# A change to a kernel

A Trainium2 kernel in raw Bass. Each change is traced through the code before it is run; then its result is given, and at the end why.

## The inputs

From the reference program:

~~~python
kernel_name = 'mk_xattn_seq_d4_seqx_r4_974c2d'
~~~

The reference program's inputs, by name, type and shape:

~~~text
x: float32 [4, 1024, 256]
ctx_1024: float32 [4, 77, 256]
mask_1x1xSxS_bk0: bool [1, 1, 1024, 1024]
L0_xattn_sa_wq: float32 [256, 256]
L0_xattn_sa_bq: float32 [256]
L0_xattn_sa_wk: float32 [256, 256]
L0_xattn_sa_bk: float32 [256]
L0_xattn_sa_wv: float32 [256, 256]
L0_xattn_sa_bv: float32 [256]
L0_xattn_sa_wo: float32 [256, 256]
L0_xattn_sa_bo: float32 [256]
L0_xattn_ca_wq: float32 [256, 256]
L0_xattn_ca_bq: float32 [256]
L0_xattn_ca_wk: float32 [256, 256]
L0_xattn_ca_bk: float32 [256]
L0_xattn_ca_wv: float32 [256, 256]
L0_xattn_ca_bv: float32 [256]
L0_xattn_ca_wo: float32 [256, 256]
L0_xattn_ca_bo: float32 [256]
L0_xattn_ff_w1: float32 [256, 1024]
L0_xattn_ff_b1: float32 [1024]
L0_xattn_ff_w2: float32 [1024, 256]
L0_xattn_ff_b2: float32 [256]
L0_xattn_ln1_g: float32 [256]
L0_xattn_ln1_b: float32 [256]
L0_xattn_ln2_g: float32 [256]
L0_xattn_ln2_b: float32 [256]
L0_xattn_ln3_g: float32 [256]
L0_xattn_ln3_b: float32 [256]
L1_xattn_Wq: float32 [3, 256, 256]
L1_xattn_bq: float32 [3, 256]
L1_xattn_Wk: float32 [3, 256, 256]
L1_xattn_bk: float32 [3, 256]
L1_xattn_Wv: float32 [3, 256, 256]
L1_xattn_bv: float32 [3, 256]
L1_xattn_gamma: float32 [3, 256]
L1_xattn_beta: float32 [3, 256]
L1_xattn_Wff: float32 [3, 256, 256]
L1_xattn_bff: float32 [3, 256]
L2_xattn_Wq: float32 [256, 256]
L2_xattn_bq: float32 [256]
L2_xattn_Wk: float32 [256, 256]
L2_xattn_bk: float32 [256]
L2_xattn_Wv: float32 [256, 256]
L2_xattn_bv: float32 [256]
L2_xattn_Wo: float32 [256, 256]
L2_xattn_bo: float32 [256]
L2_xattn_gamma: float32 [256]
L2_xattn_beta: float32 [256]
L3_xattn_Wq: float32 [256, 256]
L3_xattn_bq: float32 [256]
L3_xattn_Wk: float32 [256, 256]
L3_xattn_bk: float32 [256]
L3_xattn_Wv: float32 [256, 256]
L3_xattn_bv: float32 [256]
L3_xattn_ln_gamma: float32 [256]
L3_xattn_ln_beta: float32 [256]
~~~

## The kernel

This version passes the check below. Parts that the changes do not touch are left out, as marked.

~~~python
from contextlib import ExitStack
import concourse.bass as bass
from concourse import mybir
F32 = mybir.dt.float32
F32R = mybir.dt.float32r
BF16 = mybir.dt.bfloat16
U8 = mybir.dt.uint8
I32 = mybir.dt.int32
ALU = mybir.AluOpType
ACT = mybir.ActivationFunctionType
AX = mybir.AxisListType
P = 128
B, T, D = 4, 1024, 256
C = 77
TILES = T // P
HALF = 512
FH = D // P
FF = 4 * D
BIG = 1e30
LOWEST = -1e29
NEG = -4294967295.0
PAD = 64
RING = [0, 1, 2, 3, 6]
KM, ACC, DEN = 0, 6, 7
QM_RING = {16: [4, 5, 7], 64: [4, 5]}
SETS = 3
LEAD = {16: 5, 64: 3}
PAIR = {16: 2, 64: 1}
STACK_DMAS = {16: 4, 64: 4}
PBUFS = 6
class Attention:
    def __init__(self, number, dh, own, relu, masked, scale):
        self.number, self.dh, self.own, self.relu, self.masked, self.scale = number, dh, own, relu, masked, scale
        self.keyed = relu
        self.heads = D // dh
ATTENTIONS = [Attention(0, 16, True, False, True, 0.25), Attention(1, 16, False, False, False, 0.25),
# ... lines 37 to 39 left out
UNIT = FH * D
PHASE_UNITS = [4, 4, 8, 4, 4, 4, 4, 3]
PHASE_AT = [sum(PHASE_UNITS[:i]) * UNIT for i in range(8)]
ROWS = 4
LN_COL = [0, 2, 4]
FF_COL = 6
QK_COL = 10
VECTORS = QK_COL + 2 * len(ATTENTIONS)
class Counts:
    def __init__(self):
        self.job = self.act = self.dve = self.kq = 0
        self.slot = self.exp = self.turn = 0
        self.qm = self.m = self.placed = 0
        self.joined = self.keys = 0
        self.pv = self.acc = 0
        self.ln = self.xn = self.x = self.xb = 0
        self.bd = self.ms = self.pads = self.sums = 0
        self.stacked = (0,) * SETS
        self.phase = 0
class Step:
    def __init__(self, n, kind, a=None, by=None, bank=0, reuse=None, free=None, first=False, last=False,
                 g=0, c=0, hl=0, half=0, pair=0, head=0, t=0, tile=0, f=0, side="", source="", scaled=None,
                 part=0, row=0, into="", eps=None, own=False, buf=0, units=None):
        self.kind, self.a, self.by, self.bank, self.reuse, self.free = kind, a, by, bank, reuse, free
        self.first, self.last, self.g, self.c, self.hl, self.half, self.pair = first, last, g, c, hl, half, pair
        self.head, self.t, self.tile, self.f, self.side, self.source, self.scaled = head, t, tile, f, side, source, scaled
        self.part, self.row, self.into, self.eps, self.own, self.buf, self.units = part, row, into, eps, own, buf, units
        self.job, self.act, self.dve, self.kq, self.slot, self.exp = n.job, n.act, n.dve, n.kq, n.slot, n.exp
        self.turn, self.qm, self.m, self.placed, self.pv, self.acc = n.turn, n.qm, n.m, n.placed, n.pv, n.acc
        self.ln, self.xn, self.x, self.xb, self.bd, self.ms = n.ln, n.xn, n.x, n.xb, n.bd, n.ms
        self.pads, self.sums, self.stacked, self.phase, self.joined, self.keys = n.pads, n.sums, n.stacked, n.phase, n.joined, n.keys
        self.pv_before = 0
def schedule():
# ... lines 73 to 76 left out
    def put(kind, **place):
        steps.append(Step(n, kind, **place))
    def job(kind, by, **kw):
        n.job += 1
        n.act += by == "act"
        n.dve += by in ("dve", "both")
        n.kq += by == "both"
        jobs[n.job] = (n.act, n.dve)
        put(kind, by=by, bank=RING[(n.job - 1) % len(RING)], reuse=jobs.get(n.job - len(RING), (0, 0)), **kw)
    def turn_in(source, scaled=None, xn=0):
        for half in range(2):
            for f in range(FH):
                job("to_features", "act", source=source, scaled=scaled, half=half, f=f)
    def norm(kind, eps):
        n.ln += 1
        put("norm", into=kind, eps=eps)
        n.xn += TILES * (kind == "features")
        n.x += TILES * (kind == "x")
    def take_slot():
        n.slot += 1
        return slots.get(n.slot - 2, (0, 0))
    def attend(a):
        if not a.own:
            prepare_context(a)
        put("begin_attention", a=a)
        if a.own:
            n.pads += 1
            put("pads", a=a)
        if not a.relu and a.number < 6:
            n.xb += 1
            put("bias_x", row=1)
        if a.own:
            self_attention(a)
        elif a.dh == 16:
            cross_attention_16(a)
        else:
            cross_attention_64(a)
        put("end_attention", a=a)
    def km(a, **kw):
        free = take_slot()
        n.exp += 1
        slots[n.slot] = (n.exp, n.turn)
        put("km", a=a, free=free, buf=(n.exp - 1) % PBUFS, **kw)
    def pv(a, last, units, **kw):
        n.pv += 1
        n.acc += last
        for u in units:
            pv_of_exp[u] = n.pv
        put("pv", a=a, last=last, units=units, **kw)
    def turn(a, **kw):
        if a.own or a.dh == 64:
            free = take_slot()
            n.turn += 1
            slots[n.slot] = (n.exp, n.turn)
            put("turn", a=a, free=(*free, 0), bank=KM + 2 * ((n.slot - 1) % 2), **kw)
        else:
            used, place = take_qm_bank(a)
            n.turn += 1
            used.append((0, 0, n.turn))
            put("turn", a=a, **place, **kw)
    def take_qm_bank(a):
        if a not in qm_banks:
            qm_banks.clear()
            qm_banks[a] = []
        used, ring = qm_banks[a], QM_RING[a.dh]
        return used, dict(bank=ring[len(used) % len(ring)],
                          free=used[-len(ring)] if len(used) >= len(ring) else (0, 0, 0))
    def qm(a, **kw):
        used, place = take_qm_bank(a)
        n.qm += 1
        used.append((n.qm, 0, 0))
        put("qm", a=a, **place, **kw)
    def m(a, **kw):
        used, place = take_qm_bank(a)
        n.m += 1
        used.append((0, n.m, 0))
        put("m", a=a, **place, **kw)
        if a.own:
            n.placed += 16 * PAIR[a.dh]
    qm_banks = {}
    def stack(a, g):
        dmas = 16 * PAIR[a.dh] * (STACK_DMAS[a.dh] if a.own else 2)
        n.stacked = tuple(c + dmas * (i == g % SETS) for i, c in enumerate(n.stacked))
        put("stack", a=a, g=g)
    pv_of_exp = {}
    def kq(a, side, f, half):
        job("project_kq", "both", a=a, side=side, f=f, half=half)
    def v(a, t):
        job("project_v", "dve", a=a, t=t)
    def self_attention(a):
        per = PAIR[a.dh]
        groups = a.heads // per
        units = TILES * per
        for half in range(2):
            kq(a, "k", 0, half)
        for half in range(2):
# ... lines 173 to 176 left out
        exp0 = n.exp
        maxima = iter([(g, i) for g in range(groups) for i in range(units)])
        def take_maxima(tiles=1):
            for _ in range(tiles):
                g, i = next(maxima, (0, None))
                if i is not None:
                    for half in range(2):
                        qm(a, g=g, tile=i, half=half)
                    if i == units - 1:
                        n.joined += 1
                        put("join", a=a, g=g)
# ... lines 188 to 217 left out
        turn(a, g=groups - 1)
    def prepare_context(a):
        n.pads += 1
        put("pads", a=a)
        for f in range(FH):
            kq(a, "k", f, 0)
        v(a, 0)
        n.bd += 1
        put("spread_keys", a=a)
        if a.dh == 16:
            n.keys += 16 * 2 * a.heads
            put("stack_keys", a=a)
# ... lines 230 to 237 left out
        def rows(g):
            n.stacked = tuple(c + 32 * (i == g % SETS) for i, c in enumerate(n.stacked))
            put("rows", a=a, g=g)
# ... lines 241 to 265 left out
        turn(a, g=groups - 2)
        pv(a, True, [n.exp - 1, n.exp], g=groups - 1, c=0)
        turn(a, g=groups - 1)
    def cross_attention_64(a):
# ... lines 270 to 278 left out
        m(a, half=0)
# ... lines 280 to 282 left out
        for half in range(2):
            for g in range(a.heads // group):
# ... lines 285 to 292 left out
                pv(a, True, units, half=half, g=g)
# ... lines 294 to 297 left out
        turn(a, **pending)
    def phase(number):
        n.phase = number
        put("phase")
    def next_phase():
        put("phase_end")
    put("load")
    job("to_features_ctx", "act")
    for p in range(2):
        phase(p)
        norm("features", 1e-5)
        turn_in("xn", LN_COL[p])
        attend(ATTENTIONS[p])
        turn_in("attended")
        for t in range(TILES):
            job("add_projected", "dve", t=t)
        next_phase()
    phase(2)
    norm("features", 1e-5)
    turn_in("xn", LN_COL[2])
# ... lines 318 to 320 left out
        for half in range(2):
            job("hidden", "act", f=f, half=half)
    for t in range(TILES):
        job("add_hidden", "dve", t=t)
    next_phase()
    for p in range(3, 6):
        phase(p)
        n.sums += 1
        put("sums", own=p > 3)
        if p > 3:
            job("key_row", "act", part=0)
            job("key_row", "act", part=1)
        turn_in("x")
        attend(ATTENTIONS[p - 1])
        n.x += 1
        put("add_attended")
        norm("x", None)
        turn_in("x")
        for t in range(TILES):
            job("leaky", "dve", t=t)
        next_phase()
    phase(6)
    turn_in("x")
    attend(ATTENTIONS[5])
    turn_in("attended")
    for t in range(TILES):
        job("add_projected", "dve", t=t)
    norm("x", 1e-5)
    next_phase()
    phase(7)
    turn_in("x")
    attend(ATTENTIONS[6])
    n.x += 1
    put("add_attended")
    norm("x", 1e-6)
    next_phase()
    put("store")
# ... lines 358 to 361 left out
def attention_stack(nc, x, ctx_in, mask, mask_t, weights, rows, vectors, out):
# ... lines 363 to 367 left out
    with ctx:
        def sb(name, shape, dt=F32):
            return ctx.enter_context(nc.sbuf_tensor(name, shape, dt))
        def sem(name):
            cleared_each_batch.append(ctx.enter_context(nc.semaphore(name)))
            return cleared_each_batch[-1]
        cleared_each_batch = []
        X = sb("X", [P, TILES, D])
        XN = sb("XN", [P, TILES, D])
        HT = sb("HT", [P, FH, T])
        QK = sb("QK", [P, 4, FH, T], F32R)
        VP = sb("VP", [P, 4096 + PBUFS * T])
        STACK = sb("STACK", [P, 4 * SETS, T], F32R)
        MASK_Q = sb("MASK_Q", [P, TILES, T], BF16)
        MASK_K = sb("MASK_K", [P, TILES, T], BF16)
        W = [sb("W_even", [P, 8 * UNIT]), sb("W_odd", [P, 4 * UNIT])]
        R = [sb("R_even", [P, ROWS, D]), sb("R_odd", [P, ROWS, D])]
        KEY_ROW = sb("KEY_ROW", [P, T], BF16)
        CT = sb("CT", [P, FH, C])
        COL = sb("COL", [P, FH, VECTORS])
        ACCS = sb("ACCS", [P, 2, HALF])
        CX = ACCS[0:C, 0, 0:D]
        TMP = sb("TMP", [P, HALF])
        VEC = TMP[0:VECTORS, 0:D]
# ... lines 392 to 397 left out
        half_power = sb("half_power", [P, 2, TILES])
        stats = sb("stats", [P, TILES, 6])
        mv = sb("mv", [P, TILES, 2])
        var = sb("var", [P, TILES])
        rstd = sb("rstd", [P, TILES])
        M = sb("M", [P, 2, 2, 16])
        MJ = sb("MJ", [P, 2, 16])
        MC = sb("MC", [P, P])
        MT = sb("MT", [P, 2, P], F32R)
        MTC = TMP[:, 0:P]
        REC = sb("REC", [P, 16])
        SUM = sb("SUM", [P, 16])
        rowsum = sb("rowsum", [P, TILES])
# ... lines 411 to 418 left out
        PS = ctx.enter_context(nc.psum_tensor("PS", [P, 8, HALF], F32))
        V = VP[:, 0:4096]
        V16 = V.rearrange("p (c h e) -> p c h e", h=16, e=32)
        V64 = VP[:, 0:TILES * D].rearrange("p (c n) -> p c n", c=TILES)
        PR = VP[:, 4096:4096 + PBUFS * T].rearrange("p (u n) -> p u n", u=PBUFS)
        HID = VP[:, 0:FF // P * T].rearrange("p (f n) -> p f n", f=FF // P)
        WORDS = VP[:, 0:2 * TILES * T // 4].bitcast(I32).rearrange("p (a t n) -> p a t n", a=2, t=TILES)
        RAW = VP[:, 0:2 * TILES * T // 4].bitcast(U8).rearrange("p (a t n) -> p a t n", a=2, t=TILES)
        def spread(a, i, f):
            if a.dh == 16:
                return STACK[:, 4 + 2 * f, 0:8 * C].rearrange("p (h k) -> p h k", h=8)
            return KBD[:, i, f, 0:2, :]
        def stacked_keys(head):
            return STACK[:, 2 * (head // 8), head % 8 * C:(head % 8 + 1) * C]
        KBD = STACK[:, 0:4, :].rearrange("p a n -> p (a n)")[:, 0:4 * 8 * C].rearrange(
            "p (a f h k) -> p a f h k", a=2, f=FH, h=8)
        MS = STACK[:, 4, :].rearrange("p (a n) -> p a n", a=2)
        OF_HEAD = STACK[:, 5, 0:4 * C].rearrange("p (h k) -> p h k", h=4)
        DUMP = TMP[:, :].bitcast(BF16)
        loaded = sem("loaded")
        weights_in = [sem("weights_even"), sem("weights_odd")]
        job_filled = sem("job_filled")
        act_emptied = sem("act_emptied")
        dve_emptied = sem("dve_emptied")
        hi_written = sem("hi_written")
        xn_ready = sem("xn_ready")
        x_ready = sem("x_ready")
        var_ready = sem("var_ready")
        rstd_ready = sem("rstd_ready")
# ... lines 448 to 462 left out
        attended = sem("attended")
# ... lines 464 to 470 left out
        pool_chain = sem("pool_chain")
        stored = sem("stored")
        constants = ctx.enter_context(nc.semaphore("constants"))
        set_up = ctx.enter_context(nc.semaphore("set_up"))
        masks_in = ctx.enter_context(nc.semaphore("masks_in"))
        vectors_in = ctx.enter_context(nc.semaphore("vectors_in"))
        vectors_turned = ctx.enter_context(nc.semaphore("vectors_turned"))
        ended = ctx.enter_context(nc.semaphore("ended"))
        cleared = ctx.enter_context(nc.semaphore("cleared"))
        CONSTANTS = 1
        block = ctx.enter_context(nc.Block())
        def w(s, unit, k, lo, hi):
            base = unit * UNIT + k * D
            return W[s.phase % 2][:, base + lo:base + hi]
        def copy_of(s, group):
            return group % 2 if s.a.dh == 16 else 0
        def wait_weights(engine, s):
            engine.wait_ge(weights_in[s.phase % 2], 32 * (s.phase // 2 + 1))
        def r(s, row, parts=P):
            return R[s.phase % 2][0:parts, row, :]
        @block.sync
        def _(sp):
# ... lines 493 to 495 left out
            with nc.sync.Fori(0, B) as b:
                def load_weights(phase):
                    lo, size = PHASE_AT[phase], PHASE_UNITS[phase] * UNIT
                    sp.dma_start(W[phase % 2][:, 0:size], weights[:, lo:lo + size])\
                        .then_inc(weights_in[phase % 2], 16)
                    sp.dma_start(R[phase % 2][:, :, :], rows[phase:phase + 1].to_broadcast([P, ROWS, D]))\
                        .then_inc(weights_in[phase % 2], 16)
                for s in steps:
                    if s.kind == "phase_end" and s.phase + 2 < 8:
                        sp.wait_ge(phase_done, s.phase + 1)
                        load_weights(s.phase + 2)
                    elif s.kind == "load":
                        sp.dma_start(X[:, :, :], x[b].rearrange("(t p) d -> p t d", p=P)).then_inc(loaded, 16)
                        sp.dma_start(CX[:, :], ctx_in[b]).then_inc(loaded, 16)
                        load_weights(0)
                        load_weights(1)
# ... lines 512 to 567 left out
                    elif s.kind == "store":
                        sp.wait_ge(x_ready, s.x)
                        sp.dma_start(out[b].rearrange("(t p) d -> p t d", p=P), X[:, :, :]).then_inc(stored, 16)
                sp.wait_ge(stored, 16)
                sp.wait_ge(ended, 4 * b + 4)
                sp.sem_inc(stored, 1)
                for semaphore in cleared_each_batch:
                    sp.sem_clear(semaphore)
                sp.sem_inc(cleared, 1)
        @block.gpsimd
        def _(pool):
            made = [0]
            def then(ins):
                made[0] += 1
                ins.then_inc(set_up, 1)
                pool.wait_ge(set_up, made[0])
# ... lines 584 to 599 left out
            for t in range(8):
                then(nc.gpsimd.affine_select(out=of_head[:, :], in_=of_head[:, :], compare_op=ALU.not_equal,
                                             fill=1.0, base=-16 * t, pattern=[[-1, 16]], channel_multiplier=1))
            nc.gpsimd.drain().then_inc(constants, 1)
            with nc.gpsimd.Fori(0, B) as b:
                links = [0]
                def link(ins):
                    links[0] += 1
                    ins.then_inc(pool_chain, 1)
                    pool.wait_ge(pool_chain, links[0])
                for s in steps:
                    if s.kind == "norm":
                        pool.wait_ge(var_ready, s.ln)
                        nc.gpsimd.tensor_tensor(rstd[:, :], var[:, :], half_power[:, 1 if s.eps is None else 0, :],
                                                ALU.pow).then_inc(rstd_ready, 1)
                        pool.wait_ge(rstd_ready, s.ln)
                    elif s.kind == "bias_x":
                        pool.wait_ge(xn_ready, s.xn)
                        pool.wait_ge(job_filled, s.job)
                        wait_weights(pool, s)
                        nc.gpsimd.tensor_tensor(
                            X[:, :, :], X[:, :, :], R[s.phase % 2][:, s.row:s.row + 1, :].to_broadcast([P, TILES, D]),
                            ALU.add).then_inc(x_biased, 1)
                        pool.wait_ge(x_biased, s.xb)
                    elif s.kind == "pads":
                        pool.wait_ge(job_filled, s.job)
# ... lines 626 to 657 left out
        def _(pe):
# ... lines 659 to 666 left out
            with nc.tensor.Fori(0, B) as b:
                for s in steps:
# ... lines 669 to 689 left out
                    elif k == "to_features":
                        source = X if s.source == "x" else XN
                        for i in range(4):
                            t = 4 * s.half + i
                            if s.source == "xn":
                                pe.wait_ge(xn_ready, s.xn - TILES + t + 1)
                            elif i == 0 and s.source == "x":
                                pe.wait_ge(dve_emptied, s.dve)
                                if s.x:
                                    pe.wait_ge(x_ready, s.x)
                            last = nc.tensor.transpose(bank[:, i * P:(i + 1) * P], source[:, t, s.f * P:(s.f + 1) * P],
                                                       ident[:, :])
                        last.then_inc(job_filled, 1)
                    elif k == "key_row":
                        pe.wait_ge(diag_done, 4 * (2 * (s.phase - 4) + s.part + 1))
                        for i in range(4):
                            last = nc.tensor.matmul(bank[:, i * P:(i + 1) * P], ones[:, :], diag[:, i, :],
# ... lines 707 to 922 left out
        def _(act):
# ... lines 924 to 927 left out
            with nc.scalar.Fori(0, B) as b:
                for s in steps:
# ... lines 930 to 954 left out
                    elif k == "hidden":
# ... lines 956 to 986 left out
        def _(dve):
# ... lines 988 to 992 left out
            with nc.vector.Fori(0, B) as b:
                chain = [0]
                def link(ins):
                    chain[0] += 1
                    ins.then_inc(dve_chain, 1)
                def settle():
                    dve.wait_ge(dve_chain, chain[0])
                for s in steps:
# ... lines 1001 to 1016 left out
                    elif k == "sums":
                        dve.wait_ge(dve_emptied, s.dve)
                        link(nc.vector.tensor_reduce(rowsum[:, :], X[:, :, :], AX.X, ALU.add))
                        settle()
                        link(nc.vector.tensor_scalar(qmask[:, :], rowsum[:, :], 0.0, None, ALU.not_equal))
                        link(nc.vector.tensor_scalar(kneg[:, :], rowsum[:, :], 0.0, NEG, ALU.is_equal, ALU.mult))
                        settle()
                        nc.vector.tensor_scalar(kneg_raw[:, :], kneg[:, :], 8.0, None, ALU.mult).then_inc(sums_done, 1)
                        dve.wait_ge(sums_done, s.sums)
                    elif k == "key_row":
                        if s.part == 1:
                            dve.wait_ge(job_filled, s.job - 1)
                        for i in range(4):
                            t = 4 * s.part + i
                            nc.vector.tensor_scalar(diag[:, i, :], ident[:, :], kneg_raw[:, t:t + 1], None,
                                                    ALU.mult).then_inc(diag_done, 1)
                    elif k == "norm":
                        settle()
                        dve.wait_ge(dve_emptied, s.dve) if s.dve else None
                        for t in range(TILES):
                            link(nc.vector.bn_stats(stats[:, t, :], X[:, t, :]))
                        settle()
                        for t in range(TILES):
                            link(nc.vector.bn_aggr(mv[:, t, :], stats[:, t, :]))
                        settle()
                        if s.eps is None:
                            nc.vector.tensor_scalar(var[:, :], mv[:, :, 1], D / (D - 1.0), None,
                                                    ALU.mult).then_inc(var_ready, 1)
                        else:
                            nc.vector.tensor_scalar(var[:, :], mv[:, :, 1], s.eps, None, ALU.add).then_inc(var_ready, 1)
                        dve.wait_ge(rstd_ready, s.ln)
                        scale = rstd
                        if s.eps is None:
                            link(nc.vector.tensor_scalar(var[:, :], rstd[:, :], 1e-8, None, ALU.add))
                            settle()
                            link(nc.vector.reciprocal(SUM[:, 0:TILES], var[:, :]))
                            settle()
                            scale = SUM
                        if s.into == "features":
                            dve.wait_ge(job_filled, s.job)
                            for t in range(TILES):
                                nc.vector.tensor_scalar(XN[:, t, :], X[:, t, :], mv[:, t, 0:1], scale[:, t:t + 1],
                                                        ALU.subtract, ALU.mult).then_inc(xn_ready, 1)
                        else:
                            gamma = 1 if s.phase in (3, 4, 5, 7) else 2
                            for t in range(TILES):
                                link(nc.vector.scalar_tensor_tensor(
                                    out=XN[:, t, :], in0=X[:, t, :], scalar=mv[:, t, 0:1], in1=r(s, gamma),
                                    op0=ALU.subtract, op1=ALU.mult))
                            settle()
                            for t in range(TILES):
                                nc.vector.scalar_tensor_tensor(
                                    out=X[:, t, :], in0=XN[:, t, :], scalar=scale[:, t:t + 1], in1=r(s, gamma + 1),
                                    op0=ALU.mult, op1=ALU.add).then_inc(x_ready, 1)
                            dve.wait_ge(x_ready, s.x)
# ... lines 1072 to 1140 left out
                    elif k == "m":
# ... lines 1142 to 1152 left out
                        else:
# ... lines 1154 to 1156 left out
                            nc.vector.tensor_tensor(
                                MS[:, s.half, :].rearrange("p (t n) -> p t n", t=4),
                                MTC[:, :].rearrange("p (o n) -> p o n", o=1).to_broadcast([P, 4, P]),
                                block16[:, 4 * s.half:4 * s.half + 4].rearrange("p (t o) -> p t o", o=1)
                                .to_broadcast([P, 4, P]), ALU.mult).then_inc(m_spread, 1)
                            dve.wait_ge(m_spread, s.ms)
                    elif k == "turn":
                        dve.wait_ge(turned, s.turn)
                        if s.turn > 1:
                            dve.wait_ge(attended, s.turn - 1)
                        bank = s.bank
                        if s.a.dh == 16:
# ... lines 1169 to 1172 left out
                            for hl in range(2):
                                head = 2 * s.g + hl
                                for half in range(2):
                                    j = 2 * hl + half
                                    last = nc.vector.tensor_tensor(
                                        XN[:, 4 * half:4 * half + 4, 16 * head:16 * head + 16], vals[:, :, j, 0:16],
                                        rec[:, :, j, :].to_broadcast([P, 4, 16]), ALU.mult)
                            last.then_inc(attended, 1)
                        else:
                            vals = PS[:, bank, :].rearrange("p (k j e) -> p k j e", k=4, j=2)
# ... lines 1183 to 1202 left out
                            for j in range(2):
# ... lines 1204 to 1208 left out
                                last = nc.vector.tensor_tensor(
                                    dst, vals[:, :, j, :], to[:, :, j:j + 1].to_broadcast([P, 4, 64]), ALU.mult)
                            last.then_inc(attended, 1)
                    elif k == "end_attention":
                        dve.wait_ge(attended, s.turn)
                    elif k == "add_attended":
                        nc.vector.tensor_tensor(X[:, :, :], X[:, :, :], XN[:, :, :], ALU.add).then_inc(x_ready, 1)
                        dve.wait_ge(x_ready, s.x)
                    elif k in ("add_projected", "add_hidden"):
                        if s.t == 0:
                            dve.wait_ge(x_biased, s.xb)
                        nc.vector.tensor_tensor(X[:, s.t, :], bank[:, 0:D], X[:, s.t, :], ALU.add)\
                            .then_inc(dve_emptied, 1)
                    elif k == "leaky":
                        link(nc.vector.tensor_tensor(TMP[:, 0:D], bank[:, 0:D], r(s, 3), ALU.add))
# ... lines 1224 to 1235 left out
def kernel(**inputs):
# ... lines 1237 to 1239 left out
    def get(name):
        return np.asarray(inputs[name])
    def matrix(a):
        k = a.shape[0] // P
        return a.reshape(k, P, a.shape[1]).transpose(1, 0, 2).reshape(P, -1)
    l0, l1, l2, l3 = (f"L{i}_xattn_" for i in range(4))
# ... lines 1246 to 1257 left out
    vectors = [get(l0 + n) for n in ("ln1_g", "ln1_b", "ln2_g", "ln2_b", "ln3_g", "ln3_b")]
# ... lines 1259 to 1262 left out
    vectors = np.stack(vectors)
# ... lines 1264 to 1269 left out
    args = [nc.dram_tensor(n, a.shape, mybir.dt.from_np(a.dtype), kind="ExternalInput").ap() for n, a in arrays.items()]
    args.append(nc.dram_tensor("out", (B, T, D), F32, kind="ExternalOutput").ap())
# ... lines 1272 to 1275 left out
~~~

## The check

Each version is built for the chip and then run in the instruction-level simulator with its race detector on. The run must end, and the outputs must be finite and agree with the reference within bounds. A version can fail by a data race, a semaphore race, a deadlock, NaN or inf, wrong values, a read of memory that it has not written, or a refusal by the build. The simulator fills memory that was never written with NaN and refuses most reads of bytes that still belong to an earlier tile.

## Change 1, to the kernel above

~~~diff
--- before.py
+++ after.py
@@ -44,12 +44,15 @@
 LN_COL = [0, 2, 4]
 FF_COL = 6
 QK_COL = 10
-VECTORS = QK_COL + 2 * len(ATTENTIONS)
+NORM_COL = {3: QK_COL + 2 * len(ATTENTIONS)}
+NORM_COL.update({p: NORM_COL[3] + 2 * (p - 3) for p in (4, 5, 6)})
+VECTORS = NORM_COL[6] + 2
 class Counts:
     def __init__(self):
         self.job = self.act = self.dve = self.kq = 0
         self.slot = self.exp = self.turn = 0
         self.qm = self.m = self.placed = 0
+        self.rowsums = self.done = self.done_pool = 0
         self.joined = self.keys = 0
         self.pv = self.acc = 0
         self.ln = self.xn = self.x = self.xb = 0
@@ -59,15 +62,16 @@
 class Step:
     def __init__(self, n, kind, a=None, by=None, bank=0, reuse=None, free=None, first=False, last=False,
                  g=0, c=0, hl=0, half=0, pair=0, head=0, t=0, tile=0, f=0, side="", source="", scaled=None,
-                 part=0, row=0, into="", eps=None, own=False, buf=0, units=None):
+                 part=0, row=0, after=0, eps=None, own=False, buf=0, units=None):
         self.kind, self.a, self.by, self.bank, self.reuse, self.free = kind, a, by, bank, reuse, free
         self.first, self.last, self.g, self.c, self.hl, self.half, self.pair = first, last, g, c, hl, half, pair
         self.head, self.t, self.tile, self.f, self.side, self.source, self.scaled = head, t, tile, f, side, source, scaled
-        self.part, self.row, self.into, self.eps, self.own, self.buf, self.units = part, row, into, eps, own, buf, units
+        self.part, self.row, self.after, self.eps, self.own, self.buf, self.units = part, row, after, eps, own, buf, units
         self.job, self.act, self.dve, self.kq, self.slot, self.exp = n.job, n.act, n.dve, n.kq, n.slot, n.exp
         self.turn, self.qm, self.m, self.placed, self.pv, self.acc = n.turn, n.qm, n.m, n.placed, n.pv, n.acc
         self.ln, self.xn, self.x, self.xb, self.bd, self.ms = n.ln, n.xn, n.x, n.xb, n.bd, n.ms
         self.pads, self.sums, self.stacked, self.phase, self.joined, self.keys = n.pads, n.sums, n.stacked, n.phase, n.joined, n.keys
+        self.rowsums, self.done, self.done_pool = n.rowsums, n.done, n.done_pool
         self.pv_before = 0
 def schedule():
     steps = []
@@ -83,25 +87,43 @@
         n.kq += by == "both"
         jobs[n.job] = (n.act, n.dve)
         put(kind, by=by, bank=RING[(n.job - 1) % len(RING)], reuse=jobs.get(n.job - len(RING), (0, 0)), **kw)
-    def turn_in(source, scaled=None, xn=0):
-        for half in range(2):
-            for f in range(FH):
-                job("to_features", "act", source=source, scaled=scaled, half=half, f=f)
-    def norm(kind, eps):
+    def turn_in(source, half, scaled=None, after=0):
+        for f in range(FH):
+            job("to_features", "act", source=source, scaled=scaled, half=half, f=f, after=after)
+    def stats(half, eps):
         n.ln += 1
-        put("norm", into=kind, eps=eps)
-        n.xn += TILES * (kind == "features")
-        n.x += TILES * (kind == "x")
+        rstd_at[half] = n.ln
+        put("stats", half=half, eps=eps)
+    def normalise(half, eps):
+        n.xn += 4
+        put("normalise", half=half, eps=eps, after=rstd_at[half])
+        xn_at[half] = n.xn
+    def scale_x(half, side, row):
+        if side == "pool":
+            n.done_pool += 1
+        else:
+            n.done += 1
+        put("scale_x", half=half, side=side, row=row)
+    def add_tiles(kind, eps=None):
+        for t in range(TILES):
+            job(kind, "dve", t=t)
+            dve_at[t] = n.dve
+            if kind != "add_projected" and n.phase < 5:
+                n.rowsums += 1
+                put("rowsum", t=t, after=n.dve)
+            if eps is not None and t == 4:
+                stats(0, eps)
+            if eps is not None and t == 6:
+                normalise(0, eps)
+        if eps is not None:
+            stats(1, eps)
+            normalise(1, eps)
+    rstd_at, xn_at, dve_at = {}, {}, {}
     def take_slot():
         n.slot += 1
         return slots.get(n.slot - 2, (0, 0))
     def attend(a):
-        if not a.own:
-            prepare_context(a)
         put("begin_attention", a=a)
-        if a.own:
-            n.pads += 1
-            put("pads", a=a)
         if not a.relu and a.number < 6:
             n.xb += 1
             put("bias_x", row=1)
@@ -174,6 +196,9 @@
         for g in range(SETS):
             if g * per * a.dh < P:
                 stack(a, g)
+        if a.keyed:
+            for part in range(2):
+                job("key_row", "act", part=part)
         exp0 = n.exp
         maxima = iter([(g, i) for g in range(groups) for i in range(units)])
         def take_maxima(tiles=1):
@@ -217,8 +242,6 @@
         pv(a, True, [n.exp - k for k in range(per)][::-1], g=groups - 1, c=TILES - 1)
         turn(a, g=groups - 1)
     def prepare_context(a):
-        n.pads += 1
-        put("pads", a=a)
         for f in range(FH):
             kq(a, "k", f, 0)
         v(a, 0)
@@ -290,6 +313,8 @@
                         qm(a, tile=t, f=f)
                 if pending:
                     turn(a, **pending)
+                    if half == 1 and g == 0:
+                        stats(0, None)
                 pv(a, True, units, half=half, g=g)
                 pending = dict(half=half, g=g)
             if half == 0:
@@ -301,60 +326,83 @@
         put("phase")
     def next_phase():
         put("phase_end")
+    def prepare(number, a):
+        n.pads += 1
+        put("pads", a=a)
+        if not a.own:
+            here = n.phase
+            phase(number)
+            prepare_context(a)
+            n.phase = here
     put("load")
     job("to_features_ctx", "act")
+    phase(0)
+    prepare(0, ATTENTIONS[0])
+    for half in range(2):
+        stats(half, 1e-5)
+    for half in range(2):
+        normalise(half, 1e-5)
     for p in range(2):
-        phase(p)
-        norm("features", 1e-5)
-        turn_in("xn", LN_COL[p])
+        for half in range(2):
+            turn_in("xn", half, LN_COL[p], xn_at[half])
         attend(ATTENTIONS[p])
-        turn_in("attended")
-        for t in range(TILES):
-            job("add_projected", "dve", t=t)
+        if p == 0:
+            prepare(1, ATTENTIONS[1])
+        for half in range(2):
+            turn_in("attended", half)
+        add_tiles("add_projected", eps=1e-5)
         next_phase()
-    phase(2)
-    norm("features", 1e-5)
-    turn_in("xn", LN_COL[2])
+        phase(p + 1)
+    for half in range(2):
+        turn_in("xn", half, LN_COL[2], xn_at[half])
     n.xb += 1
     put("bias_x", row=0)
     for f in range(FF // P):
         for half in range(2):
             job("hidden", "act", f=f, half=half)
-    for t in range(TILES):
-        job("add_hidden", "dve", t=t)
+    add_tiles("add_hidden")
     next_phase()
+    prepare(3, ATTENTIONS[2])
     for p in range(3, 6):
         phase(p)
+        for half in range(2):
+            turn_in("x", half, after=dve_at[4 * half + 3])
         n.sums += 1
         put("sums", own=p > 3)
-        if p > 3:
-            job("key_row", "act", part=0)
-            job("key_row", "act", part=1)
-        turn_in("x")
         attend(ATTENTIONS[p - 1])
-        n.x += 1
-        put("add_attended")
-        norm("x", None)
-        turn_in("x")
-        for t in range(TILES):
-            job("leaky", "dve", t=t)
+        prepare(p + 1, ATTENTIONS[p])
+        for half in range(1 if p == 3 else 0, 2):
+            stats(half, None)
+        for half in range(2):
+            normalise(half, None)
+        for half in range(2):
+            turn_in("xn", half, NORM_COL[p], xn_at[half])
+        scale_x(0, "dve", row=1)
+        scale_x(1, "pool", row=1)
+        add_tiles("leaky")
         next_phase()
     phase(6)
-    turn_in("x")
+    for half in range(2):
+        turn_in("x", half, after=dve_at[4 * half + 3])
     attend(ATTENTIONS[5])
-    turn_in("attended")
-    for t in range(TILES):
-        job("add_projected", "dve", t=t)
-    norm("x", 1e-5)
+    prepare(7, ATTENTIONS[6])
+    for half in range(2):
+        turn_in("attended", half)
+    add_tiles("add_projected", eps=1e-5)
+    for half in range(2):
+        turn_in("xn", half, NORM_COL[6], xn_at[half])
+    scale_x(0, "dve", row=2)
+    scale_x(1, "pool", row=2)
     next_phase()
     phase(7)
-    turn_in("x")
     attend(ATTENTIONS[6])
-    n.x += 1
-    put("add_attended")
-    norm("x", 1e-6)
+    for half in range(2):
+        stats(half, 1e-6)
+    for half in range(2):
+        normalise(half, 1e-6)
+        scale_x(half, "dve", row=1)
+        put("store", half=half)
     next_phase()
-    put("store")
     for s in steps:
         if s.kind == "km":
             s.pv_before = pv_of_exp.get(s.exp - PBUFS, 0)
@@ -442,7 +490,9 @@
         dve_emptied = sem("dve_emptied")
         hi_written = sem("hi_written")
         xn_ready = sem("xn_ready")
-        x_ready = sem("x_ready")
+        rowsummed = sem("rowsummed")
+        x_scaled = sem("x_scaled")
+        x_scaled_pool = sem("x_scaled_pool")
         var_ready = sem("var_ready")
         rstd_ready = sem("rstd_ready")
         x_biased = sem("x_biased")
@@ -503,6 +553,8 @@
                 for s in steps:
                     if s.kind == "phase_end" and s.phase + 2 < 8:
                         sp.wait_ge(phase_done, s.phase + 1)
+                        if s.done_pool:
+                            sp.wait_ge(x_scaled_pool, s.done_pool)
                         load_weights(s.phase + 2)
                     elif s.kind == "load":
                         sp.dma_start(X[:, :, :], x[b].rearrange("(t p) d -> p t d", p=P)).then_inc(loaded, 16)
@@ -566,9 +618,10 @@
                             sp.dma_start(row.bitcast(F32), MT[hl * TILES:(hl + 1) * TILES, s.m % 2, :].bitcast(F32))\
                                 .then_inc(m_placed, 16)
                     elif s.kind == "store":
-                        sp.wait_ge(x_ready, s.x)
-                        sp.dma_start(out[b].rearrange("(t p) d -> p t d", p=P), X[:, :, :]).then_inc(stored, 16)
-                sp.wait_ge(stored, 16)
+                        sp.wait_ge(x_scaled, s.done)
+                        sp.dma_start(out[b].rearrange("(t p) d -> p t d", p=P)[:, 4 * s.half:4 * s.half + 4, :],
+                                     X[:, 4 * s.half:4 * s.half + 4, :]).then_inc(stored, 16)
+                sp.wait_ge(stored, 32)
                 sp.wait_ge(ended, 4 * b + 4)
                 sp.sem_inc(stored, 1)
                 for semaphore in cleared_each_batch:
@@ -601,6 +654,7 @@
                 then(nc.gpsimd.affine_select(out=of_head[:, :], in_=of_head[:, :], compare_op=ALU.not_equal,
                                              fill=1.0, base=-16 * t, pattern=[[-1, 16]], channel_multiplier=1))
             nc.gpsimd.drain().then_inc(constants, 1)
+            pool.wait_ge(masks_in, 33)
             with nc.gpsimd.Fori(0, B) as b:
                 links = [0]
                 def link(ins):
@@ -608,11 +662,22 @@
                     ins.then_inc(pool_chain, 1)
                     pool.wait_ge(pool_chain, links[0])
                 for s in steps:
-                    if s.kind == "norm":
+                    if s.kind == "stats":
                         pool.wait_ge(var_ready, s.ln)
-                        nc.gpsimd.tensor_tensor(rstd[:, :], var[:, :], half_power[:, 1 if s.eps is None else 0, :],
+                        tiles = slice(4 * s.half, 4 * s.half + 4)
+                        nc.gpsimd.tensor_tensor(rstd[:, tiles], var[:, tiles],
+                                                half_power[:, 1 if s.eps is None else 0, tiles],
                                                 ALU.pow).then_inc(rstd_ready, 1)
                         pool.wait_ge(rstd_ready, s.ln)
+                    elif s.kind == "scale_x" and s.side == "pool":
+                        pool.wait_ge(xn_ready, s.xn)
+                        tiles = slice(4 * s.half, 4 * s.half + 4)
+                        gamma, beta = (R[s.phase % 2][:, row:row + 1, :].to_broadcast([P, 4, D])
+                                       for row in (s.row, s.row + 1))
+                        link(nc.gpsimd.tensor_tensor(X[:, tiles, :], XN[:, tiles, :], gamma, ALU.mult))
+                        nc.gpsimd.tensor_tensor(X[:, tiles, :], X[:, tiles, :], beta, ALU.add)\
+                            .then_inc(x_scaled_pool, 1)
+                        pool.wait_ge(x_scaled_pool, s.done_pool)
                     elif s.kind == "bias_x":
                         pool.wait_ge(xn_ready, s.xn)
                         pool.wait_ge(job_filled, s.job)
@@ -622,6 +687,8 @@
                             ALU.add).then_inc(x_biased, 1)
                         pool.wait_ge(x_biased, s.xb)
                     elif s.kind == "pads":
+                        if s.turn:
+                            pool.wait_ge(attended, s.turn)
                         pool.wait_ge(job_filled, s.job)
                         if s.a.dh == 16:
                             for plane in range(4 * SETS):
@@ -692,11 +759,9 @@
                         for i in range(4):
                             t = 4 * s.half + i
                             if s.source == "xn":
-                                pe.wait_ge(xn_ready, s.xn - TILES + t + 1)
+                                pe.wait_ge(xn_ready, s.after - 3 + i)
                             elif i == 0 and s.source == "x":
-                                pe.wait_ge(dve_emptied, s.dve)
-                                if s.x:
-                                    pe.wait_ge(x_ready, s.x)
+                                pe.wait_ge(dve_emptied, s.after)
                             last = nc.tensor.transpose(bank[:, i * P:(i + 1) * P], source[:, t, s.f * P:(s.f + 1) * P],
                                                        ident[:, :])
                         last.then_inc(job_filled, 1)
@@ -952,6 +1017,12 @@
                         nc.scalar.activation(QK[:, part, s.f, s.half * HALF:s.half * HALF + n], bank[:, 0:n],
                                              ACT.Relu if s.a.relu else ACT.Identity,
                                              bias=COL[:, s.f, col:col + 1]).then_inc(hi_written, 1)
+                    elif k == "rowsum":
+                        act.wait_ge(dve_emptied, s.after)
+                        if s.t > 1:
+                            act.wait_ge(rowsummed, s.rowsums - 2)
+                        nc.scalar.activation(ACCS[:, s.t % 2, 0:D], X[:, s.t, :], ACT.Copy,
+                                             accum_out=rowsum[:, s.t:s.t + 1]).then_inc(rowsummed, 1)
                     elif k == "hidden":
                         col = FF_COL + s.f // 2
                         nc.scalar.activation(HID[:, s.f, s.half * HALF:(s.half + 1) * HALF], bank, ACT.Relu,
@@ -1015,9 +1086,7 @@
                             link(nc.vector.tensor_scalar(cdiag[:, i, :], ident[0:C, 0:C], cneg_raw[:, 0:1], None,
                                                          ALU.mult))
                     elif k == "sums":
-                        dve.wait_ge(dve_emptied, s.dve)
-                        link(nc.vector.tensor_reduce(rowsum[:, :], X[:, :, :], AX.X, ALU.add))
-                        settle()
+                        dve.wait_ge(rowsummed, s.rowsums)
                         link(nc.vector.tensor_scalar(qmask[:, :], rowsum[:, :], 0.0, None, ALU.not_equal))
                         link(nc.vector.tensor_scalar(kneg[:, :], rowsum[:, :], 0.0, NEG, ALU.is_equal, ALU.mult))
                         settle()
@@ -1030,45 +1099,46 @@
                             t = 4 * s.part + i
                             nc.vector.tensor_scalar(diag[:, i, :], ident[:, :], kneg_raw[:, t:t + 1], None,
                                                     ALU.mult).then_inc(diag_done, 1)
-                    elif k == "norm":
+                    elif k == "stats":
                         settle()
-                        dve.wait_ge(dve_emptied, s.dve) if s.dve else None
-                        for t in range(TILES):
+                        if s.dve:
+                            dve.wait_ge(dve_emptied, s.dve)
+                        tiles = range(4 * s.half, 4 * s.half + 4)
+                        for t in tiles:
                             link(nc.vector.bn_stats(stats[:, t, :], X[:, t, :]))
                         settle()
-                        for t in range(TILES):
+                        for t in tiles:
                             link(nc.vector.bn_aggr(mv[:, t, :], stats[:, t, :]))
                         settle()
+                        tiles = slice(4 * s.half, 4 * s.half + 4)
                         if s.eps is None:
-                            nc.vector.tensor_scalar(var[:, :], mv[:, :, 1], D / (D - 1.0), None,
+                            nc.vector.tensor_scalar(var[:, tiles], mv[:, tiles, 1], D / (D - 1.0), None,
                                                     ALU.mult).then_inc(var_ready, 1)
                         else:
-                            nc.vector.tensor_scalar(var[:, :], mv[:, :, 1], s.eps, None, ALU.add).then_inc(var_ready, 1)
-                        dve.wait_ge(rstd_ready, s.ln)
+                            nc.vector.tensor_scalar(var[:, tiles], mv[:, tiles, 1], s.eps, None,
+                                                    ALU.add).then_inc(var_ready, 1)
+                    elif k == "normalise":
+                        dve.wait_ge(rstd_ready, s.after)
+                        tiles = slice(4 * s.half, 4 * s.half + 4)
                         scale = rstd
                         if s.eps is None:
-                            link(nc.vector.tensor_scalar(var[:, :], rstd[:, :], 1e-8, None, ALU.add))
+                            link(nc.vector.tensor_scalar(SUM[:, tiles], rstd[:, tiles], 1e-8, None, ALU.add))
                             settle()
-                            link(nc.vector.reciprocal(SUM[:, 0:TILES], var[:, :]))
+                            link(nc.vector.reciprocal(REC[:, tiles], SUM[:, tiles]))
                             settle()
-                            scale = SUM
-                        if s.into == "features":
-                            dve.wait_ge(job_filled, s.job)
-                            for t in range(TILES):
-                                nc.vector.tensor_scalar(XN[:, t, :], X[:, t, :], mv[:, t, 0:1], scale[:, t:t + 1],
-                                                        ALU.subtract, ALU.mult).then_inc(xn_ready, 1)
-                        else:
-                            gamma = 1 if s.phase in (3, 4, 5, 7) else 2
-                            for t in range(TILES):
-                                link(nc.vector.scalar_tensor_tensor(
-                                    out=XN[:, t, :], in0=X[:, t, :], scalar=mv[:, t, 0:1], in1=r(s, gamma),
-                                    op0=ALU.subtract, op1=ALU.mult))
-                            settle()
-                            for t in range(TILES):
-                                nc.vector.scalar_tensor_tensor(
-                                    out=X[:, t, :], in0=XN[:, t, :], scalar=scale[:, t:t + 1], in1=r(s, gamma + 1),
-                                    op0=ALU.mult, op1=ALU.add).then_inc(x_ready, 1)
-                            dve.wait_ge(x_ready, s.x)
+                            scale = REC
+                        dve.wait_ge(job_filled, s.job)
+                        for t in range(4 * s.half, 4 * s.half + 4):
+                            nc.vector.tensor_scalar(XN[:, t, :], X[:, t, :], mv[:, t, 0:1], scale[:, t:t + 1],
+                                                    ALU.subtract, ALU.mult).then_inc(xn_ready, 1)
+                    elif k == "scale_x" and s.side == "dve":
+                        dve.wait_ge(xn_ready, s.xn)
+                        tiles = slice(4 * s.half, 4 * s.half + 4)
+                        gamma, beta = (R[s.phase % 2][:, row:row + 1, :].to_broadcast([P, 4, D])
+                                       for row in (s.row, s.row + 1))
+                        link(nc.vector.tensor_tensor(X[:, tiles, :], XN[:, tiles, :], gamma, ALU.mult))
+                        settle()
+                        nc.vector.tensor_tensor(X[:, tiles, :], X[:, tiles, :], beta, ALU.add).then_inc(x_scaled, 1)
                     elif k == "project_kq":
                         dve.wait_ge(hi_written, s.kq)
                         n = HALF if s.side == "q" or s.a.own else C
@@ -1161,6 +1231,9 @@
                                 .to_broadcast([P, 4, P]), ALU.mult).then_inc(m_spread, 1)
                             dve.wait_ge(m_spread, s.ms)
                     elif k == "turn":
+                        adds = s.a.relu or s.a.number == 6
+                        if s.done_pool:
+                            dve.wait_ge(x_scaled_pool, s.done_pool)
                         dve.wait_ge(turned, s.turn)
                         if s.turn > 1:
                             dve.wait_ge(attended, s.turn - 1)
@@ -1178,6 +1251,7 @@
                                         XN[:, 4 * half:4 * half + 4, 16 * head:16 * head + 16], vals[:, :, j, 0:16],
                                         rec[:, :, j, :].to_broadcast([P, 4, 16]), ALU.mult)
                             last.then_inc(attended, 1)
+                            tiles, cols = slice(0, TILES), slice(32 * s.g, 32 * s.g + 32)
                         else:
                             vals = PS[:, bank, :].rearrange("p (k j e) -> p k j e", k=4, j=2)
                             sums = PS[:, bank + 1, :].rearrange("p (k c j e) -> p k c j e", k=4, c=2, j=2)
@@ -1209,17 +1283,26 @@
                                 last = nc.vector.tensor_tensor(
                                     dst, vals[:, :, j, :], to[:, :, j:j + 1].to_broadcast([P, 4, 64]), ALU.mult)
                             last.then_inc(attended, 1)
+                            if s.a.own:
+                                tiles, cols = slice(0, TILES), slice(64 * s.g, 64 * s.g + 64)
+                            else:
+                                tiles, cols = slice(4 * s.half, 4 * s.half + 4), slice(128 * s.g, 128 * s.g + 128)
+                        if adds:
+                            dve.wait_ge(attended, s.turn)
+                            link(nc.vector.tensor_tensor(X[:, tiles, cols], X[:, tiles, cols], XN[:, tiles, cols],
+                                                         ALU.add))
                     elif k == "end_attention":
                         dve.wait_ge(attended, s.turn)
-                    elif k == "add_attended":
-                        nc.vector.tensor_tensor(X[:, :, :], X[:, :, :], XN[:, :, :], ALU.add).then_inc(x_ready, 1)
-                        dve.wait_ge(x_ready, s.x)
                     elif k in ("add_projected", "add_hidden"):
                         if s.t == 0:
                             dve.wait_ge(x_biased, s.xb)
                         nc.vector.tensor_tensor(X[:, s.t, :], bank[:, 0:D], X[:, s.t, :], ALU.add)\
                             .then_inc(dve_emptied, 1)
                     elif k == "leaky":
+                        if s.t == 0:
+                            dve.wait_ge(x_scaled, s.done)
+                        if s.t == 4:
+                            dve.wait_ge(x_scaled_pool, s.done_pool)
                         link(nc.vector.tensor_tensor(TMP[:, 0:D], bank[:, 0:D], r(s, 3), ALU.add))
                         settle()
                         link(nc.vector.scalar_tensor_tensor(out=TMP[:, D:2 * D], in0=TMP[:, 0:D], scalar=0.2,
@@ -1260,6 +1343,8 @@
     vectors += [get(l0 + n) for n in ("sa_bq", "sa_bk", "ca_bq", "ca_bk")]
     vectors += [get(l1 + n)[i] for i in range(3) for n in ("bq", "bk")]
     vectors += [get(l + n) for l in (l2, l3) for n in ("bq", "bk")]
+    vectors += [get(l1 + n)[i] for i in range(3) for n in ("gamma", "beta")]
+    vectors += [get(l2 + n) for n in ("gamma", "beta")]
     vectors = np.stack(vectors)
     mask = np.ascontiguousarray(get("mask_1x1xSxS_bk0").reshape(T, T))
     mask, mask_t = (np.ascontiguousarray(a).view(np.int32) for a in (mask, mask.T))
~~~

### Trace

1. Hunks in order.
   - `NORM_COL` is added and `VECTORS` grows. `Counts` and `Step` gain `rowsums`, `done`, `done_pool` and `after`.
   - `norm` splits into `stats` and `normalise` per half. `scale_x` and `add_tiles` are new.
   - `key_row` moves into `self_attention`. `pads` and `prepare_context` move a phase earlier. One `stats(0, None)` sits inside `cross_attention_64`.
   - `x_ready` gives way to `x_scaled`, `x_scaled_pool` and `rowsummed`. The store is halved and `stored` is awaited at 32.
   - Pool gets `masks_in` 33, an `attended` wait and `scale_x`. PE waits on `s.after`. ACT gets `rowsum`. DVE adds attended columns to X inside `turn`.
   - The host appends eight vectors.

2. Columns. With seven attentions the old `VECTORS` is 10+14=24. `NORM_COL` is 24, 26, 28, 30 and `VECTORS` is 32. The host appends three L1 gamma/beta pairs and one L2 pair, which land at 24..31. `VEC` is `TMP[0:32, 0:256]`, legal in 128 partitions. `COL` grows by 2·8·4=64 bytes. The declarations that complete the SBUF sum are left out, so the total cannot be formed.

3. Tile counts. The first `normalise(0)` gives `xn`=4 and `xn_at[0]`=4; half 1 gives 8. PE waits `s.after - 3 + i`: 1,2,3,4, then 5,6,7,8. In `add_tiles`, `stats(0)` comes after job t=4 and waits for `dve_emptied` through that tile, so tiles 0..3 are written. `normalise(0)` after t=6 writes XN[0:4], which PE read as the "attended" source. `dve.wait_ge(job_filled, s.job)` is past those transposes. `rstd_at[0]` is one less than `rstd_at[1]`, and a single engine increments `rstd_ready`, so the earlier value is unambiguous.

4. Can `stats` overwrite `var` while Pool reads it? Halves use disjoint columns. Before the same half comes round, DVE has run `dve.wait_ge(rstd_ready, s.after)`. In the other direction Pool overwrites `rstd` only after `var_ready` from a later DVE instruction. In phase 3 `stats(0, None)` comes from the attention and the phase loop starts at 1, so no double write there. A second dh-64 cross attention would make one, but the rest of `ATTENTIONS` is left out. The `adds` code gives dh-16 turns `tiles, cols`; relu attentions use the factor 8 of dh 64, so number 6 being dh 16 is the reading that fits. Nothing printed shows a fault.

5. Does the early `stats(0, None)` see finished X? It follows the last pending turn of half 0. Each add there is a `link`, and `stats` opens with `settle()`. Later turns write tiles 4..7 only. `normalise` uses SUM and REC, both DVE scratch, with a `settle()` after each write.

6. `scale_x`. In phases 3 to 6 DVE writes X[0:4] and Pool X[4:8]. Both wait `xn_ready` at `s.xn`, when every `normalise` read of X is complete. Pool's two instructions are chained by `link`, which waits; DVE's by `link` and `settle()`. Leaky t=0 waits `x_scaled`, t=4 waits `x_scaled_pool`. Row 1 for phases 3-5 and 7 and row 2 for phase 6 equal the old `gamma` choice. For R being reloaded, SP now waits `x_scaled_pool` before `load_weights`.

7. Phase 6 to 7 has no leaky. Does the first add in `turn` read X[0:4] before the beta add lands? DVE never waits `x_scaled` there. The Trainium skill's VectorE page warns that the drain does not make a same-engine read-after-write safe; a semaphore does. The add has `dve.wait_ge(attended, s.turn)` directly before it, met by a DVE multiply issued after the beta add. The PSUM page calls the VectorE queue strict FIFO, and that awaited completion lies behind the beta add. Tiles 4..7 have `dve.wait_ge(x_scaled_pool, s.done_pool)` at the top of `turn`. That wait also protects XN, which Pool reads while scaling, from the turn's writes. Closed.

8. In-turn adds against other X accesses. PE transposed X before producing the scores that a turn depends on. ACT row sums are all awaited by `dve.wait_ge(rowsummed, s.rowsums)` at `sums`. Successive adds cover disjoint columns: 32g, 64g, or 128g within a half.

9. `rowsum`. Phases 2, 3 and 4 make eight each: 8, 16, 24, consumed by `sums` in phases 3, 4 and 5. ACCS alternates on `t % 2`. At t=2 the wait is for count `rowsums-2`, the t=0 sum. At t=0 of a later phase, the older sums were awaited by DVE and reach ACT through `dve_emptied`. ACCS attention readers precede the final turn. An ACTIVATE with an accumulator output is legal, and only exact zero matters to `qmask` and `kneg`.

10. Early `pads`. Pool waits `attended` for all turns and `job_filled`, so V and STACK readers are finished, including HID readers for `prepare(3)`. In phase 0, `s.turn` is 0 and pads could hit RAW in VP during mask set-up; `pool.wait_ge(masks_in, 33)` stands before the loop. The source of count 33 is left out; it exceeds the 32 of two DMAs, which fits an increment after conversion.

11. Early context work. `prepare(1, ...)` runs jobs with phase 1 weights, loaded at start. `prepare(5, ...)` in phase 4 uses W_odd, loaded after phase 3's end; `prepare(7, ...)` uses the load after phase 5's end. No reload of that parity is due until the target phase ends, so no cycle with SP forms. `n.phase = here` restores row and copy choices. V and STACK are not used again before the target attention, and HID is filled only in phase 2, after attention 1.

12. `key_row`. `diag_done` expects 4 then 8 in phase 4, 12 and 16 in phase 5, and DVE issues four per part. Part 1 waits until part 0's matmul has read `diag`. The DVE wait before KEY_ROW is used, and any alias of `diag`, are left out.

13. X transposes. `dve_at[3]` and `dve_at[7]` come from the latest hidden or leaky tiles, whose X writes carry `dve_emptied`. Phase 6's `bias_x` waits `job_filled` past those transposes, hence past all leaky writes.

14. Store. Half 0 waits `x_scaled` at its own `s.done`, half 1 at one more. The two DMAs give 32 and SP waits 32 before clearing. Each half's X is untouched after its store. The new semaphores go through `sem()`, so they are cleared each batch.

15. No printed line gives a failure. The riskiest new access is the phase 7 add reading X after the split `scale_x`, closed by `dve.wait_ge(attended, s.turn)` and the `x_scaled_pool` wait. Remaining doubt lies in left-out lines: KEY_ROW waits, the `masks_in` count, space. A pass is the forecast; a data race is the next likeliest outcome.

Verdict before the run: it passes the check (chance of passing: 75 in 100).

### Result

The version passed the check.

## Why change 1 passed

A near version failed with a data race:

~~~text
RaceCondition: Single-core race (core 0)
WRITE(XN) without proper synchronization with prior op READ(XN) which is Pool instruction #116, but this WRITE is only synchronized with Pool instructions through #115.
Prior Instruction I-942 :  PL TensorTensor wait:S[xn_ready]>=56 out=[dt.float32@X_set+1024:[[2048, 128], [1, 1024]]] in=[dt.float32@XN_set+1024:[[2048, 128], [1, 1024]], dt.float32@R_even_set+512:[[1024, 128], [0, 4], [1, 256]]] op=AluOpType.mult  update:S[pool_chain]++1
[cut]
~~~

From that version to this one (the hunks that bear on the fault; 7 others are left out):

~~~diff
--- before.py
+++ after.py
@@ -1233,4 +1233,6 @@
                     elif k == "turn":
                         adds = s.a.relu or s.a.number == 6
+                        if s.done_pool:
+                            dve.wait_ge(x_scaled_pool, s.done_pool)
                         dve.wait_ge(turned, s.turn)
                         if s.turn > 1:
@@ -1288,6 +1290,4 @@
                         if adds:
                             dve.wait_ge(attended, s.turn)
-                            if s.scaled_pool:
-                                dve.wait_ge(x_scaled_pool, s.scaled_pool)
                             link(nc.vector.tensor_tensor(X[:, tiles, cols], X[:, tiles, cols], XN[:, tiles, cols],
                                                          ALU.add))
~~~

The fragile place is XN at the passage from phase 6 to phase 7. `scale_x(1, "pool", row=2)` makes Pool multiply `XN[:, tiles, :]` by gamma for tiles 4 to 7, and the next DVE writes to XN are the turns of phase 7. Phases 3 to 5 have a leaky step between, whose t=4 waits for `x_scaled_pool`; phase 6 has none.

The passing version puts `dve.wait_ge(x_scaled_pool, s.done_pool)` at the head of `turn`, before any write of XN. Pool increments that semaphore on the beta add, after `link` has waited for the multiply, so it covers the XN read.

The near version had the same wait only under `if adds:`, after the turn's XN writes. It ordered the X add but not those writes. Its message names Pool's read: `xn_ready` at 56 is seven pairs of halves times eight tiles (8 at start, then 16, 24, 32, 40, 48, 56 after phase 6), `X_set+1024` is tile 4, and `R_even_set+512` is row 2. That is phase 6's multiply. The writer is not printed; likely it is a phase 7 turn.

The deciding rule comes from the message: a write needs a wait that covers the prior read on the other engine. Seven other hunks between the versions are not printed; they are described only as not bearing on the fault.

The trace in hindsight. The forecast was right. Step 7 decided it: it says the `x_scaled_pool` wait "also protects XN, which Pool reads while scaling, from the turn's writes". Step 15 ranks the X add as riskiest, but names that same wait.

Step 8, "PE transposed X before producing the scores", is false for phase 7: there the source is XN, through `turn_in("xn", half, NORM_COL[6], xn_at[half])`.

Step 11, "uses W_odd" of `prepare(5, ...)`, is false: `put("sums", own=p > 3)` marks the attention of phase 5 as own, so `prepare` puts only `pads`.

Step 4's reading of head sizes is a guess. Steps 2, 9, 10 and 12 lean on left-out lines for space, ACCS readers, the `masks_in` count and KEY_ROW. The pass settles those doubts as far as the build and the simulator go; the chip was not run.

To carry over. When work that reads a shared buffer moves to another engine, check that its completion wait stands before the next overwrite of its source, not only before the next use of its output; look first at the phase that lacks the step which elsewhere carries the wait.
